# A change to a kernel

A Trainium2 kernel in raw Bass. Each change is traced through the code before it is run; then its result is given, and at the end why.

## The inputs

From the reference program:

~~~python
kernel_name = 'mk_rec_standalone_d1_rec_r8_67ad18'
~~~

The reference program's inputs, by name, type and shape:

~~~text
r_coords: float32 [2048, 10, 2]
r_region_idx: int32 [2048, 10]
r_poi_idx: int32 [2048, 10]
r_car_idx: int32 [2048]
r_week_idx: int32 [2048]
r_time_idx: int32 [2048]
L0_rec_region_tbl: float32 [1250, 8]
L0_rec_poi_tbl: float32 [64, 4]
L0_rec_car_tbl: float32 [62500, 16]
L0_rec_week_tbl: float32 [7, 3]
L0_rec_time_tbl: float32 [1440, 8]
L0_rec_W_rp: float32 [12, 32]
L0_rec_b_rp: float32 [32]
L0_rec_W_co: float32 [2, 8]
L0_rec_b_co: float32 [8]
L0_rec_conv_w: float32 [3, 40, 32]
L0_rec_conv_b: float32 [32]
L0_rec_Wih0: float32 [1024, 59]
L0_rec_Whh0: float32 [1024, 256]
L0_rec_bih0: float32 [1024]
L0_rec_bhh0: float32 [1024]
L0_rec_Wih1: float32 [1024, 256]
L0_rec_Whh1: float32 [1024, 256]
L0_rec_bih1: float32 [1024]
L0_rec_bhh1: float32 [1024]
L0_rec_W1: float32 [256, 512]
L0_rec_b1: float32 [512]
L0_rec_W2: float32 [512, 1024]
L0_rec_b2: float32 [1024]
L0_rec_W3: float32 [1024, 512]
L0_rec_b3: float32 [512]
~~~

## The kernel

This version passes the check below. Parts that the changes do not touch are left out, as marked.

~~~python
from contextlib import ExitStack
import concourse.bass as bass
from concourse import mybir
F32 = mybir.dt.float32
F32R = mybir.dt.float32r
F16 = mybir.dt.float16
BF16 = mybir.dt.bfloat16
I32 = mybir.dt.int32
ALU = mybir.AluOpType
ACT = mybir.ActivationFunctionType
AX = mybir.AxisListType
P = 128
NCOL = 512
GATE_I, GATE_F, GATE_G, GATE_O = range(4)
GATE_ORDER = (GATE_I, GATE_G, GATE_F, GATE_O)
HI, LO = 0, 1
DMA = 16
EXP_ONE = 1 << 23
EXP_MASK = 0x7F800000
EXP_LEAST = 121 * EXP_ONE
SCALE_FROM = (127 + 14 + 127) * EXP_ONE
UNSCALE_BY = 14 * EXP_ONE
class Cell:
    def __init__(self, layer, t, counts, bank0, before, slots=None, first=False, last=False, batch=None,
                 x_part=None):
        self.layer, self.t, self.first, self.last = layer, t, first, last
        self.batch, self.x_part = batch, x_part
        self.left = None
        self.leaves = False
        self.opens_f = layer == 0 and isinstance(t, int) and t == 1
        self.tile, self.half, self.rec, self.split = counts
        self.bank0 = bank0
        self.before = before
        self.read_slot, self.write_slot = slots if slots else ((t + 1) % 2, t % 2)
        self.gates = [g for g in GATE_ORDER if not (first and g == GATE_F)]
    def place(self, j, g):
        return j * len(self.gates) + self.gates.index(g)
    def bank(self, j, g):
        return (self.bank0 + self.place(j, g)) % 4
def stages(eng, nbatch, steps):
# ... lines 41 to 43 left out
    class Base:
        def __init__(self, n):
            self.batch = n
            reg = (lambda v: v) if isinstance(n, int) else snap
            self.tiles, self.halves, self.recs = reg(n * tiles), reg(n * halves), reg(n * (halves - 2))
        def tile(self, t):
            return self.tiles + (8 * t - 2 if t else 0)
        def counts(self, layer, t):
            rec = self.recs + (2 * t - 2 if t else 0)
            return self.tile(t), self.halves + 2 * t, rec, (self.halves if layer == 0 else self.recs) + 2 * t
    def cell(base, layer, t, bank0, before):
        x_part = {(0, 0): 0, (0, 1): 1, (1, 0): 2}.get((layer, t))
        return "cell", Cell(layer, t, base.counts(layer, t), bank0, before, first=(t == 0),
                            last=(layer == 1 and t == last_t), batch=base.batch, x_part=x_part)
    def body(n, following):
        base = Base(n)
        bank = 14 % 4
        yield cell(base, 1, 0, bank, (0, base.tile(2)))
        bank = (bank + 6) % 4
        with eng.Fori(0, steps - 4) as u:
# ... lines 64 to 67 left out
            yield "cell", Cell(0, t, (tile + 8, half + 2, rec + 2, half + 2), bank, (1, tile), slots=(odd, even))
            yield "cell", Cell(1, None, (tile, half, rec, rec + 2), bank, (0, tile + 16), slots=(even, odd))
        yield cell(base, 0, last_t - 1, bank, (1, base.tile(last_t - 2)))
        if following:
            yield "turn", n + 1, 0
            yield "turn", n + 1, 1
            yield "turn_emb", n + 1
        yield cell(base, 1, last_t - 2, bank, (0, base.tile(last_t)))
        yield cell(base, 0, last_t, bank, (1, base.tile(last_t - 1)))
# ... lines 77 to 82 left out
        before = (0, base.tiles + tiles)
        if following:
            yield "emb_gates", n + 1, 1
            after = Base(n + 1)
            opening = cell(after, 0, 0, bank, (1, base.tile(last_t)))
            opening[1].left = upper[1]
            yield opening
            bank = (bank + 6) % 4
            before = (0, after.tile(1))
            yield "emb_gates", n + 1, 2
            yield "conv", n + 1, 1
            yield cell(base, 1, last_t, bank, before)
            yield cell(after, 0, 1, bank, (1, base.tiles + tiles))
        else:
            yield cell(base, 1, last_t, bank, (1, base.tile(last_t)))
        yield "head", n
    assert tiles * 2 % 4 == 0
    base = Base(0)
    yield ("w1",)
    yield ("wx",)
    yield "parts", 0
    yield ("band",)
    yield "w12", 0
    yield ("poi",)
    yield "w12", 1
    yield ("scales",)
    yield "parts", 1
    yield "turn", 0, 0
    yield "conv", 0, 0
    yield "turn_emb", 0
    yield "parts", 2
    yield "emb_gates", 0, 0
    yield "head_weights", 0
    yield "emb_gates", 0, 1
    yield cell(base, 0, 0, 0, None)
    yield "turn", 0, 1
    yield "head_weights", 1
    yield "emb_gates", 0, 2
    yield "conv", 0, 1
    yield "head_weights", 2
    yield cell(base, 0, 1, 6 % 4, (0, base.tile(1)))
    yield ("set_up_done",)
    with eng.Fori(0, nbatch - 1) as n:
        yield from body(n, True)
    yield from body(nbatch - 1, False)
def build(nc, d):
    B, T, _ = d["r_coords"].shape
    REG, D_REG = d["region_tbl"].shape
    POI, D_POI = d["poi_tbl"].shape
    CAR, D_CAR = d["car_tbl"].shape
    WEEK, D_WEEK = d["week_tbl"].shape
    TIME, D_TIME = d["time_tbl"].shape
    D_RP = d["W_rp"].shape[1]
    D_CO = d["W_co"].shape[1]
    TAPS, D_NV, D_CONV = d["conv_w"].shape
    D_FEAT = D_REG + D_POI + 2
    D_EMB = D_CAR + D_WEEK + D_TIME
    D_X = D_CONV + D_EMB
    GATES, H = d["Whh0"].shape
    HK = H // P
    M = GATES // P
    D1, D2, D3 = d["W1"].shape[1], d["W2"].shape[1], d["W3"].shape[1]
    STEPS = T - TAPS + 1
    NB = B // NCOL
    GR = NCOL // P
    TT = P // D_CONV
    CH = STEPS // TT
    WIN = (TT + TAPS - 1)
    KF = WIN * D_FEAT
    Q = 32
    assert HK == 2 and M == 8 and CH == 2 and D_RP + D_CO == D_NV and D_CONV == Q and D_EMB <= Q
    assert POI & (POI - 1) == 0
    with ExitStack() as ctx:
        def sb(name, shape, dt, stack=ctx):
            return stack.enter_context(nc.sbuf_tensor(name, shape, dt))
        def sem(name):
            return ctx.enter_context(nc.semaphore(name))
# ... lines 160 to 162 left out
        idx_wrap = sb("idx_wrap", [P, NB * GR, T], F32)
# ... lines 164 to 166 left out
        emb = sb("emb", [P, GR, 4, Q], F32)
        feat_t = sb("feat_t", [KF, CH, NCOL], F32)
        relu_part = sb("relu_part", [P, NCOL], F32)
        neg_part = sb("neg_part", [P, NCOL], F32)
        tanh_part = sb("tanh_part", [P, NCOL], F32)
        conv_hi = sb("conv_hi", [P, CH, NCOL], F32R)
        conv_lo = sb("conv_lo", [P, CH, NCOL], F32R)
        emb_tanh = sb("emb_tanh", [P, NCOL], F32)
        emb_in = sb("emb_in", [P, NCOL], F32R)
        wx = sb("wx", [3 * Q, GATES], F32R)
        we = sb("we", [P, GATES], F32R)
# ... lines 178 to 181 left out
        conv_bias = sb("conv_bias", [P, 1], F32)
        gate_bias = sb("gate_bias", [P, 2, M], F32)
        unscale = sb("unscale", [P, 2, M], F32)
        ident = sb("ident", [P, P], F32)
        ident16 = sb("ident16", [P, P], F16)
        before_first = sb("before_first", [P, 1], F32)
        with ExitStack() as early:
            poi_all = sb("poi_all", [POI, NCOL * T], I32, early)
            poi_hot = sb("poi_hot", [POI, NCOL * T], BF16, early)
        x_in = sb("x_in", [3 * Q, STEPS, NCOL], F32R)
        emb_gates = sb("emb_gates", [P, M, NCOL], F32)
        with ExitStack() as setup:
            w1_nat = sb("w1_nat", [P, HK, D1], F32, setup)
# ... lines 195 to 198 left out
            PAD = (WIN - 1) * D_FEAT
# ... lines 200 to 204 left out
            poi_tbl = sb("poi_tbl", [POI, D_POI], F32, setup)
            poi_rest = sb("poi_rest", [POI, 2, D_POI], F32, setup)
            poi_part = sb("poi_part", [POI, 3, D_POI], BF16, setup)
            poi_number = sb("poi_number", [POI, 1], F32, setup)
            b2_col = sb("b2_col", [P, D2 // P], F32, setup)
            w_part = sb("w_part", [P, 2, M, H], F16, setup)
            w_nat.extend(sb(f"w_nat{i}", [P, M, H], F32, setup) for i in (1, 2))
            w3 = sb("w3", [P, D2 // P, D3], F32, setup)
            w12_t = sb("w12_t", [P, D2 // P, H + 1], F32, setup)
            b3_row = sb("b3_row", [P, D3], F32, setup)
            bias_in = sb("bias_in", [P, 2, 2, M], F32, setup)
            row_max = sb("row_max", [P, 3, M], F32, setup)
            exp_bits = sb("exp_bits", [P, 2, M], I32, setup)
            row_scale = sb("row_scale", [P, 2, M], F32, setup)
        gates, cell_c, tanh_c, h_part = [], [], [], []
        for layer in range(2):
            gates.append(sb(f"gates{layer}", [P, HK, 4, NCOL], F32))
            cell_c.append(sb(f"cell_c{layer}", [P, HK, NCOL], F32))
            tanh_c.append(sb(f"tanh_c{layer}", [P, HK, NCOL], F32))
            h_part.append(sb(f"h_part{layer}", [P, 2, 2, HK, NCOL], F16))
            if layer == 0:
                h_full = sb("h_full", [P, HK, NCOL], F32)
                ig = sb("ig", [P, HK, NCOL], F32)
        h_last = sb("h_last", [P, 2, HK, NCOL], F32R)
        y = sb("y", [P, GR, D3], F32)
        acc = ctx.enter_context(nc.psum_tensor("acc", [P, 4, NCOL], F32))
        aux = ctx.enter_context(nc.psum_tensor("aux", [P, 4, NCOL], F32))
        idx_in = {k: sem(f"{k}_in") for k in idx_raw}
        coords_in = sem("coords_in")
        poi_all_in, poi_tbl_in = sem("poi_all_in"), sem("poi_tbl_in")
        w_in = [sem(f"w_in{i}") for i in range(3)]
        wx_in = sem("wx_in")
        bias_loaded = sem("bias_loaded")
        proj_in = sem("proj_in")
        w1_in, w2_in, w3_in = sem("w1_in"), sem("w2_in"), sem("w3_in")
# ... lines 240 to 243 left out
        idx_step, idx_ready = sem("idx_step"), sem("idx_ready")
        number_ready = sem("number_ready")
        poi_step, poi_hot_ready, poi_acc, poi_put = sem("poi_step"), sem("poi_hot_ready"), sem("poi_acc"), sem("poi_put")
        coords_put = sem("coords_put")
        emb_copied = sem("emb_copied")
        prep = sem("prep")
        bias_ready = sem("bias_ready")
        wx_scaled, scaled = sem("wx_scaled"), sem("scaled")
        part_hi, part_lo = sem("part_hi"), sem("part_lo")
# ... lines 253 to 262 left out
        conv_acc = sem("conv_acc")
        relu_done, neg_done, tanh_done = sem("relu_done"), sem("neg_done"), sem("tanh_done")
        elu_step, conv_hi_put, conv_lo_put = sem("elu_step"), sem("conv_hi_put"), sem("conv_lo_put")
        x_put = [sem("x0_put"), sem("x1_put"), sem("x2_put")]
        def both(name):
            return [sem(f"{name}{layer}") for layer in range(2)]
        gate_acc, gate_act = both("gate_acc"), both("gate_act")
        gate_sum = sem("gate_sum")
        ig_done, fc_done, c_done, tanh_c_done = both("ig_done"), both("fc_done"), both("c_done"), both("tanh_c_done")
        h_full_done, h_hi_done, h_done = both("h_full_done"), both("h_hi_done"), both("h_done")
        last_step = sem("last_step")
        y_acc, y_put, y_out = sem("y_acc"), sem("y_put"), sem("y_out")
        ahead = 2
        TABLES_FIRST, TABLES = 1, 2
        OWN_STEPS = (WIN, T - WIN)
        tables = {"region": d["region_tbl"], "poi": d["poi_tbl"], "car": d["car_tbl"],
                  "week": d["week_tbl"], "time": d["time_tbl"]}
        EMB_PARTS = [[(j, g, i) for i, g in enumerate((GATE_I, GATE_G, GATE_O))] for j in range(HK)]
        EMB_PARTS.append([(j, GATE_F, 2 * j) for j in range(HK)])
        EMB_BEFORE = (0, 3, 6)
        PART_BANKS = ((0, 1, 2, 3), (1, 2, 1, 2), (0, 1, 0, 1))
        W12_TILES = (range(D2 // P // 2), range(D2 // P // 2, D2 // P))
        HEAD_BANKS = (acc[:, 3, :], aux[:, 3, :], aux[:, 0, :])
        acc_read = (gate_sum, gate_act[1])
        X_DMAS = (3 * DMA, 3 * (TT - 1) * DMA, 3 * TT * DMA)
        def is_first(n):
            return isinstance(n, int) and n == 0
        def rows_count(n, c):
            return (n * TABLES + TABLES_FIRST) * GR * OWN_STEPS[c] * DMA
        block = ctx.enter_context(nc.Block())
        @block.sync
        def _(sp):
            def load(out, src, loaded):
                sp.dma_start(out, src, allow_slow_non_contiguous=True).then_inc(loaded, DMA)
            def load_rows(k):
                load(idx_raw[k][:, :, :].rearrange("p (n g) t -> p n g t", g=GR),
                     d[f"r_{k}_idx"].rearrange("(n p g) t -> p n g t", p=P, g=GR), idx_in[k])
            load_rows("region")
            load(w_nat[0][:, :, :], d["Whh0"].rearrange("(m p) k -> p m k", p=P), w_in[0])
            for k in ("car", "week", "time"):
                load(idx_raw[k][:, :, 0].rearrange("p (n g) -> p n g", g=GR),
                     d[f"r_{k}_idx"].rearrange("(n p g) -> p n g", p=P, g=GR), idx_in[k])
            sp.wait_ge(zeroed, 3)
            wih0 = d["Wih0"].rearrange("(m p) k -> p m k", p=P)
            for q in range(3):
                load(wx_nat[:, :, q * Q:q * Q + D_CONV], wih0[:, :, 0:D_CONV], wx_in)
            for q in range(3, 7):
                load(wx_nat[:, :, q * Q:q * Q + D_EMB], wih0[:, :, D_CONV:D_X], wx_in)
            load(w1_nat[:, :, :], d["W1"].rearrange("(a p) n -> p a n", p=P), w1_in)
            load(w1_t[:, :, H], d["b1"].rearrange("(k p) -> p k", p=P), w1_in)
            load(w2[:, :, :], d["W2"].rearrange("(k p) n -> p k n", p=P), w2_in)
            load(b2_col[:, :], d["b2"].rearrange("(k p) -> p k", p=P), w2_in)
            load(proj_t[0:D_RP, PAD:PAD + D_REG + D_POI], d["W_rp"].rearrange("i o -> o i"), proj_in)
            load(proj_t[D_RP:D_NV, PAD + D_REG + D_POI:PAD + D_FEAT], d["W_co"].rearrange("i o -> o i"), proj_in)
            load(conv_w[:, :, :], d["conv_w"].rearrange("k i o -> i k o"), proj_in)
            load(proj_bias[0:D_RP, 0], d["b_rp"], proj_in)
            load(proj_bias[D_RP:D_NV, 0], d["b_co"], proj_in)
            for k in range(TT):
                load(conv_b[k * D_CONV:(k + 1) * D_CONV, 0], d["conv_b"], proj_in)
            load(poi_all[:, :], d["r_poi_idx"][0:NCOL, :].rearrange("(a b) t -> a (b t)", a=1)
                 .partition_broadcast(POI)[:, 0, :], poi_all_in)
            load(poi_tbl[:, :], d["poi_tbl"], poi_tbl_in)
            load(coords[:, :, :].rearrange("p (n g) x -> p n g x", g=GR),
                 d["r_coords"].rearrange("(n p g) t c -> p n g (t c)", p=P, g=GR), coords_in)
            for layer in range(2):
                for i, k in enumerate(("bih", "bhh")):
                    load(bias_in[:, layer, i, :], d[f"{k}{layer}"].rearrange("(m p) -> p m", p=P), bias_loaded)
            for i, k in ((1, "Wih1"), (2, "Whh1")):
                load(w_nat[i][:, :, :], d[k].rearrange("(m p) k -> p m k", p=P), w_in[i])
            load(w3[:, :, :], d["W3"].rearrange("(k p) n -> p k n", p=P), w3_in)
            load(b3_row[:, :], d["b3"].rearrange("(a n) -> a n", a=1).partition_broadcast(P)[:, 0, :], w3_in)
            load_rows("poi")
            out_rows = d["out"].rearrange("(n p g) o -> p n g o", p=P, g=GR)
            for stage in stages(sp, NB, STEPS):
                kind = stage[0]
                if kind == "conv":
                    n, c = stage[1:]
                    sp.wait_ge(conv_hi_put, n * CH + c + 1)
                    sp.wait_ge(conv_lo_put, n * CH + c + 1)
                    for k in range(TT):
                        t = c * TT + k
                        put = x_put[0 if t == 0 else c + 1]
                        for q, part in enumerate((conv_hi, conv_lo, conv_hi)):
                            sp.dma_start(x_in[q * Q:(q + 1) * Q, t, :].bitcast(F32),
                                         part[k * D_CONV:(k + 1) * D_CONV, c, :].bitcast(F32)).then_inc(put, DMA)
                elif kind == "head":
                    n = stage[1]
                    for g in range(GR):
                        sp.wait_ge(y_put, n * GR + g + 1)
                        sp.dma_start(out_rows[:, n, g, :], y[:, g, :]).then_inc(y_out, DMA)
            sp.wait_ge(y_out, NB * GR * DMA)
        @block.gpsimd
        def _(pool):
# ... lines 356 to 361 left out
            nc.gpsimd.affine_select(out=ident[:, :], in_=ident[:, :], compare_op=ALU.not_equal, fill=1.0,
                                    base=0, pattern=[[-1, P]], channel_multiplier=1).then_inc(ident_ready, 1)
            nc.gpsimd.iota(poi_number[:, :], pattern=[[0, 1]], base=0, channel_multiplier=1,
                           allow_small_or_imprecise_dtypes=True).then_inc(number_ready, 1)
            pool.wait_ge(zeroed, 3)
            for n in range(NB):
# ... lines 368 to 373 left out
                def gather(k, out, g, t, landed):
                    pool.indirect_dma_start(out, None, tables[k],
                                            bass.IndirectOffsetOnAxis(ap=idx[k][:, n * GR + g, t:t + 1], axis=0)
                                            ).then_inc(landed, DMA)
                def gather_steps(c):
                    begin = 0 if c == 0 else OWN_STEPS[0]
                    for g in range(GR):
                        for t in range(begin, begin + OWN_STEPS[c]):
                            gather("region", feat[:, g, t, 0:D_REG], g, t, rows_in[c])
                            if n:
                                gather("poi", feat[:, g, t, D_REG:D_REG + D_POI], g, t, rows_in[c])
# ... lines 385 to 387 left out
                if n == 0:
                    pool.wait_ge(coords_in, DMA)
                nc.gpsimd.tensor_copy(feat[:, :, :, D_REG + D_POI:D_FEAT],
                                      coords[:, n * GR:(n + 1) * GR, :].rearrange("p g (t c) -> p g t c", c=2)
# ... lines 392 to 394 left out
                for g in range(GR):
                    gather("car", emb[:, g, 0, 0:D_CAR], g, 0, emb_rows_in)
                    gather("week", emb[:, g, 0, D_CAR:D_CAR + D_WEEK], g, 0, emb_rows_in)
                    gather("time", emb[:, g, 0, D_CAR + D_WEEK:D_EMB], g, 0, emb_rows_in)
                pool.wait_ge(emb_rows_in, (n + 1) * 3 * GR * DMA)
                nc.gpsimd.tensor_copy(emb[:, :, 1:4, :], emb[:, :, 0, :].unsqueeze(2).to_broadcast([P, GR, 3, Q])
                                      ).then_inc(emb_copied, 1)
                gather_steps(1)
        @block.scalar
        def _(act):
            for stage in stages(act, NB, STEPS):
# ... lines 406 to 417 left out
                elif kind == "w12":
                    act.wait_ge(w2_in, 2 * DMA)
                    for m in W12_TILES[stage[1]]:
                        act.wait_ge(w12_acc, m + 1)
# ... lines 422 to 468 left out
                elif kind == "cell":
                    s = stage[1]
                    layer = s.layer
                    if s.before is None:
                        act.wait_ge(prep, 5)
                        act.wait_ge(bias_ready, 1)
                    for j in range(HK):
                        if layer == 1:
                            act.wait_ge(h_done[1], ahead + s.half + j - 1)
                        for g in s.gates:
                            count = s.tile + s.place(j, g) + 1
                            if layer == 0:
                                act.wait_ge(gate_sum, count)
                                source = gates[0][:, j, g, :]
                            else:
                                act.wait_ge(gate_acc[1], count)
                                source = acc[:, s.bank(j, g), :]
                            m = g * HK + j
                            nc.scalar.activation(gates[layer][:, j, g, :], source,
                                                 ACT.Tanh if g == GATE_G else ACT.Sigmoid,
                                                 bias=gate_bias[:, layer, m:m + 1],
                                                 scale=unscale[:, layer, m:m + 1]).then_inc(gate_act[layer], 1)
                        act.wait_ge(c_done[layer], s.half + j + 1)
# ... lines 492 to 496 left out
        def _(dve):
            nc.vector.memset(before_first[:, :], 0.0).then_inc(h_done[1], ahead)
            def indices(i, k, rows):
                dve.wait_ge(idx_in[k], DMA)
                raw = idx_raw[k]
                wrap = idx_wrap[:, :, 0:raw.shape[2]]
                if i:
                    dve.wait_ge(idx_ready, i)
                nc.vector.tensor_scalar(wrap, raw[:, :, :], 0.0, float(rows), ALU.is_lt, ALU.mult
                                        ).then_inc(idx_step, 1)
                dve.wait_ge(idx_step, 2 * i + 1)
                nc.vector.tensor_tensor(wrap, wrap, raw[:, :, :], ALU.add).then_inc(idx_step, 1)
                dve.wait_ge(idx_step, 2 * i + 2)
                nc.vector.tensor_scalar(idx[k][:, :, :], wrap, 0.0, float(rows - 1), ALU.max, ALU.min
                                        ).then_inc(idx_ready, 1)
            indices(0, "region", REG)
# ... lines 513 to 517 left out
            def row_scales(layer, matrices, steps):
                for i in matrices:
                    dve.wait_ge(w_in[i], DMA)
                    nc.vector.tensor_reduce(row_max[:, i, :], w_nat[i][:, :, :], AX.X, ALU.max,
                                            apply_absolute_value=True).then_inc(prep, 1)
                steps += len(matrices)
                dve.wait_ge(prep, steps)
                if len(matrices) == 2:
                    nc.vector.tensor_tensor(row_max[:, 1, :], row_max[:, 1, :], row_max[:, 2, :], ALU.max
                                            ).then_inc(prep, 1)
                    steps += 1
                    dve.wait_ge(prep, steps)
                bits = exp_bits[:, layer, :]
                nc.vector.tensor_scalar(bits, row_max[:, layer, :].bitcast(I32), EXP_MASK, None,
                                        ALU.bitwise_and).then_inc(prep, 1)
                dve.wait_ge(prep, steps + 1)
                nc.vector.tensor_scalar(bits, bits, float(EXP_LEAST), None, ALU.max).then_inc(prep, 1)
                dve.wait_ge(prep, steps + 2)
                nc.vector.tensor_scalar(row_scale[:, layer, :].bitcast(I32), bits, -1.0, float(SCALE_FROM),
                                        ALU.mult, ALU.add).then_inc(prep, 1)
                nc.vector.tensor_scalar(unscale[:, layer, :].bitcast(I32), bits, float(-UNSCALE_BY), None,
                                        ALU.add).then_inc(prep, 1)
                dve.wait_ge(prep, steps + 4)
            def scale_weights(i):
                layer = 0 if i == 0 else 1
                nc.vector.tensor_tensor(w_nat[i][:, :, :], w_nat[i][:, :, :],
                                        row_scale[:, layer, :].unsqueeze(2).to_broadcast([P, M, H]), ALU.mult
                                        ).then_inc(scaled, 1)
            def low_parts(i):
                dve.wait_ge(part_hi, i + 1)
                nc.vector.tensor_tensor(w_part[:, LO, :, :], w_nat[i][:, :, :], w_part[:, HI, :, :], ALU.subtract
                                        ).then_inc(part_lo, 1)
            row_scales(0, (0,), 0)
            scale_weights(0)
            def add_embeddings(s, j, g):
                dve.wait_ge(gate_acc[0], s.tile + s.place(j, g) + 1)
                nc.vector.tensor_tensor(gates[0][:, j, g, :], acc[:, s.bank(j, g), :], emb_gates[:, g * HK + j, :],
                                        ALU.add).then_inc(gate_sum, 1)
            def sums(s, layer, j):
                dve.wait_ge(emb_gates_put, s.batch * M + EMB_BEFORE[j + 1])
                for g in s.gates:
                    add_embeddings(s, j, g)
            def update_c(s, layer, j):
                tile = s.tile + j * len(s.gates)
                c = cell_c[layer][:, j, :]
                i_gate, f_gate, g_gate = (gates[layer][:, j, g, :] for g in (GATE_I, GATE_F, GATE_G))
                if layer == 0 and not s.first:
                    if s.opens_f:
                        dve.wait_ge(emb_gates_put, (s.batch + 1) * M)
                    for g in s.gates[0:-1]:
                        add_embeddings(s, j, g)
                dve.wait_ge(gate_act[layer], tile + 2)
                if s.first:
                    nc.vector.tensor_tensor(c, i_gate, g_gate, ALU.mult).then_inc(c_done[layer], 1)
                else:
                    nc.vector.tensor_tensor(ig[:, j, :], i_gate, g_gate, ALU.mult).then_inc(ig_done[layer], 1)
                if not s.first:
# ... lines 575 to 579 left out
                    dve.wait_ge(fc_done[layer], s.rec + (j + 1))
                    nc.vector.tensor_tensor(c, c, ig[:, j, :], ALU.add).then_inc(c_done[layer], 1)
            def update_h(s, layer, j):
                split = s.split + j
# ... lines 584 to 586 left out
                if s.last:
# ... lines 588 to 592 left out
                    nc.vector.tensor_tensor(h_last[:, LO, j, :], h_full[:, j, :], h_last[:, HI, j, :].bitcast(F32),
                                            ALU.subtract).then_inc(h_done[layer], 1)
                    return
                hi = h_part[layer][:, s.write_slot, HI, j, :]
# ... lines 597 to 600 left out
                dve.wait_ge(h_hi_done[layer], split + 1)
                nc.vector.tensor_tensor(lo, h_full[:, j, :], hi, ALU.subtract).then_inc(h_done[layer], 1)
            for stage in stages(dve, NB, STEPS):
                kind = stage[0]
                if kind == "wx":
                    dve.wait_ge(wx_in, 7 * DMA)
                    nc.vector.tensor_tensor(wx_nat[:, :, :], wx_nat[:, :, :],
                                            row_scale[:, 0, :].unsqueeze(2).to_broadcast([P, M, 7 * Q]), ALU.mult
                                            ).then_inc(wx_scaled, 1)
                    for b in range(4):
                        out, rows = (wx, 3 * Q) if b < 2 else (we, 4 * Q)
                        cols = slice(b % 2 * NCOL, (b % 2 + 1) * NCOL)
                        bank = (b + 2) % 4
                        dve.wait_ge(wx_hi_put, b + 1)
                        nc.vector.tensor_tensor(out[2 * Q:rows, cols], acc[2 * Q:rows, bank, :],
                                                out[2 * Q:rows, cols].bitcast(F32), ALU.subtract
                                                ).then_inc(wx_lo_put, 1)
                elif kind == "parts":
                    i = stage[1]
                    low_parts(i)
                    if i == 0:
                        dve.wait_ge(bias_loaded, 4 * DMA)
                        nc.vector.tensor_tensor(gate_bias[:, :, :], bias_in[:, :, 0, :], bias_in[:, :, 1, :],
                                                ALU.add).then_inc(bias_ready, 1)
                    if i == 2:
                        indices(4, "poi", POI)
                elif kind == "band":
                    dve.wait_ge(band_acc, 2)
                    nc.vector.tensor_copy(conv_band[:, :], aux[0:KF, 0, 0:P]).then_inc(band_put, 1)
                    nc.vector.tensor_tensor(conv_bias[:, :], aux[:, 1, 0:1], conv_b[:, :], ALU.add).then_inc(band_put, 1)
                elif kind == "poi":
                    dve.wait_ge(poi_all_in, DMA)
                    nc.vector.tensor_scalar(poi_all[:, :], poi_all[:, :], float(-POI), float(POI - 1), ALU.max, ALU.min
                                            ).then_inc(poi_step, 1)
                    dve.wait_ge(poi_step, 1)
                    nc.vector.tensor_scalar(poi_all[:, :], poi_all[:, :], POI - 1, None, ALU.bitwise_and
                                            ).then_inc(poi_step, 1)
                    dve.wait_ge(poi_step, 2)
                    dve.wait_ge(number_ready, 1)
                    nc.vector.tensor_scalar(poi_hot[:, :], poi_all[:, :], poi_number[:, 0:1], None, ALU.is_equal
                                            ).then_inc(poi_hot_ready, 1)
                    dve.wait_ge(poi_tbl_in, DMA)
                    rest = poi_tbl
                    for i in range(3):
                        nc.vector.tensor_copy(poi_part[:, i, :], rest[:, :] if i == 0 else poi_rest[:, i - 1, :]
                                              ).then_inc(poi_hot_ready, 1)
                        if i < 2:
                            dve.wait_ge(poi_hot_ready, i + 2)
                            nc.vector.tensor_tensor(poi_rest[:, i, :], rest[:, :] if i == 0 else poi_rest[:, i - 1, :],
                                                    poi_part[:, i, :], ALU.subtract).then_inc(poi_step, 1)
                            dve.wait_ge(poi_step, i + 3)
                    dve.wait_ge(poi_acc, 1)
                    part_rows = aux[:, 3, 0:GR * T * 3 * D_POI].rearrange("p (r s) -> p r s", s=3 * D_POI)
                    nc.vector.tensor_copy(poi_sum[:, :, :], part_rows[:, :, 2 * D_POI:3 * D_POI]
                                          ).then_inc(poi_step, 1)
                    dve.wait_ge(poi_step, 5)
                    nc.vector.tensor_tensor(poi_sum[:, :, :], poi_sum[:, :, :], part_rows[:, :, D_POI:2 * D_POI],
                                            ALU.add).then_inc(poi_step, 1)
                    dve.wait_ge(poi_step, 6)
                    nc.vector.tensor_tensor(feat[:, :, :, D_REG:D_REG + D_POI],
                                            poi_sum[:, :, :].rearrange("p (g t) f -> p g t f", g=GR),
                                            part_rows[:, :, 0:D_POI].rearrange("p (g t) f -> p g t f", g=GR),
                                            ALU.add).then_inc(poi_put, 1)
                elif kind == "scales":
                    row_scales(1, (1, 2), 5)
                    scale_weights(1)
                    scale_weights(2)
                elif kind == "turn_emb":
                    n = stage[1]
                    dve.wait_ge(emb_act, n + 1)
                    nc.vector.tensor_copy(emb_in[:, :], emb_tanh[:, :]).then_inc(emb_step, 1)
                    dve.wait_ge(emb_step, n + 1)
                    for q in (1, 3):
                        rows = slice(q * Q, (q + 1) * Q)
                        nc.vector.tensor_tensor(emb_in[rows, :], emb_tanh[rows, :], emb_in[rows, :].bitcast(F32),
                                                ALU.subtract).then_inc(emb_ready, 1)
                elif kind == "conv":
                    n, c = stage[1:]
                    chunk = n * CH + c
                    dve.wait_ge(relu_done, chunk + 1)
                    nc.vector.tensor_scalar(neg_part[:, :], aux[:, 3, :], conv_bias[:, 0:1], 0.0,
                                            ALU.add, ALU.min).then_inc(neg_done, 1)
                    dve.wait_ge(tanh_done, chunk + 1)
                    nc.vector.tensor_scalar(neg_part[:, :], tanh_part[:, :], -1.0, 1.0, ALU.mult, ALU.add
                                            ).then_inc(elu_step, 1)
                    dve.wait_ge(elu_step, chunk * 4 + 1)
                    nc.vector.reciprocal(neg_part[:, :], neg_part[:, :]).then_inc(elu_step, 1)
                    dve.wait_ge(elu_step, chunk * 4 + 2)
                    nc.vector.scalar_tensor_tensor(neg_part[:, :], tanh_part[:, :], 2.0, neg_part[:, :],
                                                   ALU.mult, ALU.mult).then_inc(elu_step, 1)
                    dve.wait_ge(elu_step, chunk * 4 + 3)
                    nc.vector.tensor_tensor(relu_part[:, :], relu_part[:, :], neg_part[:, :], ALU.add
                                            ).then_inc(elu_step, 1)
                    dve.wait_ge(elu_step, chunk * 4 + 4)
                    if not is_first(n):
                        for i in ((0, 1) if c == 0 else (2,)):
                            dve.wait_ge(x_put[i], n * X_DMAS[i])
                    nc.vector.tensor_copy(conv_hi[:, c, :], relu_part[:, :]).then_inc(conv_hi_put, 1)
                    dve.wait_ge(conv_hi_put, chunk + 1)
                    nc.vector.tensor_tensor(conv_lo[:, c, :], relu_part[:, :], conv_hi[:, c, :].bitcast(F32),
                                            ALU.subtract).then_inc(conv_lo_put, 1)
                elif kind == "head_weights" and stage[1] < HK:
                    a = stage[1]
                    dve.wait_ge(head_put, a + 1)
                    nc.vector.tensor_tensor(w_head[:, LO, a, :], HEAD_BANKS[a], w_head[:, HI, a, :].bitcast(F32),
                                            ALU.subtract).then_inc(head_low_put, 1)
                elif kind == "head_weights" and stage[1] == HK:
                    dve.wait_ge(head_acc, HK + 1)
                    dve.wait_ge(w3_in, 2 * DMA)
                    nc.vector.tensor_tensor(b_head[:, :], HEAD_BANKS[HK], b3_row[:, :], ALU.add).then_inc(head_put, 1)
                elif kind == "cell":
                    s = stage[1]
                    layer = s.layer
                    if s.first and layer == 0:
                        sums(s, layer, 0)
                        if s.left is not None:
                            update_h(s.left, 1, 1)
                        update_c(s, layer, 0)
# ... lines 719 to 722 left out
                    elif layer == 0:
# ... lines 724 to 726 left out
                        update_h(s, layer, 1)
                    else:
                        update_c(s, layer, 0)
                        update_h(s, layer, 0)
# ... lines 731 to 733 left out
                elif kind == "head":
                    n = stage[1]
                    for g in range(GR):
                        dve.wait_ge(y_acc, n * GR + g + 1)
                        nc.vector.tensor_tensor(y[:, g, :], aux[:, g, :], b_head[:, :], ALU.add
                                                ).then_inc(y_put, 1)
                    if not isinstance(n, int):
                        dve.wait_ge(y_out, (n + 1) * GR * DMA)
        @block.tensor
        def _(pe):
            pe.wait_ge(ident_ready, 1)
            for stage in stages(pe, NB, STEPS):
                kind = stage[0]
                if kind == "w1":
                    pe.wait_ge(w1_in, 2 * DMA)
                    for k in range(D1 // P):
                        for a in range(HK):
# ... lines 751 to 785 left out
                elif kind == "band":
                    pe.wait_ge(part_put, 2)
                    pe.wait_ge(proj_in, (5 + TT) * DMA)
                    for s in range(TT):
                        for k in range(TAPS):
# ... lines 791 to 799 left out
                elif kind == "poi":
                    pe.wait_ge(part_put, 2 * HK)
                    pe.wait_ge(poi_hot_ready, 4)
                    hot = poi_hot[:, :].rearrange("k (p g t) -> k g t p", g=GR, t=T)
                    for g in range(GR):
# ... lines 805 to 809 left out
                elif kind == "w12":
                    pe.wait_ge(w1_put, 2)
                    pe.wait_ge(w2_in, 2 * DMA)
                    pe.wait_ge(wx_lo_put, 4)
                    for m in W12_TILES[stage[1]]:
# ... lines 815 to 869 left out
                elif kind == "head_weights":
                    a = stage[1]
                    if a == 0:
                        pe.wait_ge(w3_in, 2 * DMA)
                        pe.wait_ge(w12_put, 2 * D2 // P)
                    elif a == 1:
                        pe.wait_ge(relu_done, 1)
# ... lines 877 to 885 left out
                elif kind == "cell":
# ... lines 887 to 893 left out
                    for j in range(HK):
                        for g in s.gates:
# ... lines 896 to 917 left out
                            if not s.first:
                                for c in range(HK):
                                    if opens:
                                        pe.wait_ge(h_done[layer], s.half + (c - 1 + (ahead if layer == 1 else 0)))
                                    for a, b in ((HI, HI), (HI, LO), (LO, HI)):
                                        mm = nc.tensor.matmul(bank, wh[:, own_w, a, c, rows],
# ... lines 924 to 937 left out
_PREFIX = "L0_rec_"
_OUT = (2048, 512)
def kernel(**inputs):
# ... lines 941 to 946 left out
    for name, value in inputs.items():
        a = _np.ascontiguousarray(value)
        arrays[f"in_{name}"] = a
        tensors[name.replace(_PREFIX, "")] = nc.dram_tensor(f"in_{name}", a.shape, _mybir.dt.from_np(a.dtype),
                                                            kind="ExternalInput").ap()
    tensors["out"] = nc.dram_tensor("out_0", _OUT, _mybir.dt.from_np(_np.dtype("float32")),
# ... lines 953 to 956 left out
~~~

## The check

Each version is built for the chip and then run in the instruction-level simulator with its race detector on. The run must end, and the outputs must be finite and agree with the reference within bounds. A version can fail by a data race, a semaphore race, a deadlock, NaN or inf, wrong values, a read of memory that it has not written, or a refusal by the build. The simulator fills memory that was never written with NaN and refuses most reads of bytes that still belong to an earlier tile.

## Change 1, to the kernel above

~~~diff
--- before.py
+++ after.py
@@ -103,16 +103,16 @@
     yield "parts", 0
     yield ("band",)
     yield "w12", 0
+    yield ("scales",)
     yield ("poi",)
-    yield "w12", 1
-    yield ("scales",)
     yield "parts", 1
     yield "turn", 0, 0
+    yield "w12", 1
     yield "conv", 0, 0
     yield "turn_emb", 0
+    yield "head_weights", 0
     yield "parts", 2
     yield "emb_gates", 0, 0
-    yield "head_weights", 0
     yield "emb_gates", 0, 1
     yield cell(base, 0, 0, 0, None)
     yield "turn", 0, 1
@@ -281,7 +281,7 @@
         EMB_PARTS.append([(j, GATE_F, 2 * j) for j in range(HK)])
         EMB_BEFORE = (0, 3, 6)
         PART_BANKS = ((0, 1, 2, 3), (1, 2, 1, 2), (0, 1, 0, 1))
-        W12_TILES = (range(D2 // P // 2), range(D2 // P // 2, D2 // P))
+        W12_TILES = (range(D2 // P - 2), range(D2 // P - 2, D2 // P))
         HEAD_BANKS = (acc[:, 3, :], aux[:, 3, :], aux[:, 0, :])
         acc_read = (gate_sum, gate_act[1])
         X_DMAS = (3 * DMA, 3 * (TT - 1) * DMA, 3 * TT * DMA)
@@ -310,6 +310,9 @@
                 load(wx_nat[:, :, q * Q:q * Q + D_EMB], wih0[:, :, D_CONV:D_X], wx_in)
             load(w1_nat[:, :, :], d["W1"].rearrange("(a p) n -> p a n", p=P), w1_in)
             load(w1_t[:, :, H], d["b1"].rearrange("(k p) -> p k", p=P), w1_in)
+            load(poi_all[:, :], d["r_poi_idx"][0:NCOL, :].rearrange("(a b) t -> a (b t)", a=1)
+                 .partition_broadcast(POI)[:, 0, :], poi_all_in)
+            load(poi_tbl[:, :], d["poi_tbl"], poi_tbl_in)
             load(w2[:, :, :], d["W2"].rearrange("(k p) n -> p k n", p=P), w2_in)
             load(b2_col[:, :], d["b2"].rearrange("(k p) -> p k", p=P), w2_in)
             load(proj_t[0:D_RP, PAD:PAD + D_REG + D_POI], d["W_rp"].rearrange("i o -> o i"), proj_in)
@@ -319,9 +322,6 @@
             load(proj_bias[D_RP:D_NV, 0], d["b_co"], proj_in)
             for k in range(TT):
                 load(conv_b[k * D_CONV:(k + 1) * D_CONV, 0], d["conv_b"], proj_in)
-            load(poi_all[:, :], d["r_poi_idx"][0:NCOL, :].rearrange("(a b) t -> a (b t)", a=1)
-                 .partition_broadcast(POI)[:, 0, :], poi_all_in)
-            load(poi_tbl[:, :], d["poi_tbl"], poi_tbl_in)
             load(coords[:, :, :].rearrange("p (n g) x -> p n g x", g=GR),
                  d["r_coords"].rearrange("(n p g) t c -> p n g (t c)", p=P, g=GR), coords_in)
             for layer in range(2):
@@ -549,6 +549,27 @@
                                         ).then_inc(part_lo, 1)
             row_scales(0, (0,), 0)
             scale_weights(0)
+            def poi_one_hot():
+                dve.wait_ge(poi_all_in, DMA)
+                nc.vector.tensor_scalar(poi_all[:, :], poi_all[:, :], float(-POI), float(POI - 1), ALU.max, ALU.min
+                                        ).then_inc(poi_step, 1)
+                dve.wait_ge(poi_step, 1)
+                nc.vector.tensor_scalar(poi_all[:, :], poi_all[:, :], POI - 1, None, ALU.bitwise_and
+                                        ).then_inc(poi_step, 1)
+                dve.wait_ge(poi_step, 2)
+                dve.wait_ge(number_ready, 1)
+                nc.vector.tensor_scalar(poi_hot[:, :], poi_all[:, :], poi_number[:, 0:1], None, ALU.is_equal
+                                        ).then_inc(poi_hot_ready, 1)
+                dve.wait_ge(poi_tbl_in, DMA)
+                rest = poi_tbl
+                for k in range(3):
+                    nc.vector.tensor_copy(poi_part[:, k, :], rest[:, :] if k == 0 else poi_rest[:, k - 1, :]
+                                          ).then_inc(poi_hot_ready, 1)
+                    if k < 2:
+                        dve.wait_ge(poi_hot_ready, k + 2)
+                        nc.vector.tensor_tensor(poi_rest[:, k, :], rest[:, :] if k == 0 else poi_rest[:, k - 1, :],
+                                                poi_part[:, k, :], ALU.subtract).then_inc(poi_step, 1)
+                        dve.wait_ge(poi_step, k + 3)
             def add_embeddings(s, j, g):
                 dve.wait_ge(gate_acc[0], s.tile + s.place(j, g) + 1)
                 nc.vector.tensor_tensor(gates[0][:, j, g, :], acc[:, s.bank(j, g), :], emb_gates[:, g * HK + j, :],
@@ -619,9 +640,7 @@
                     i = stage[1]
                     low_parts(i)
                     if i == 0:
-                        dve.wait_ge(bias_loaded, 4 * DMA)
-                        nc.vector.tensor_tensor(gate_bias[:, :, :], bias_in[:, :, 0, :], bias_in[:, :, 1, :],
-                                                ALU.add).then_inc(bias_ready, 1)
+                        poi_one_hot()
                     if i == 2:
                         indices(4, "poi", POI)
                 elif kind == "band":
@@ -629,26 +648,6 @@
                     nc.vector.tensor_copy(conv_band[:, :], aux[0:KF, 0, 0:P]).then_inc(band_put, 1)
                     nc.vector.tensor_tensor(conv_bias[:, :], aux[:, 1, 0:1], conv_b[:, :], ALU.add).then_inc(band_put, 1)
                 elif kind == "poi":
-                    dve.wait_ge(poi_all_in, DMA)
-                    nc.vector.tensor_scalar(poi_all[:, :], poi_all[:, :], float(-POI), float(POI - 1), ALU.max, ALU.min
-                                            ).then_inc(poi_step, 1)
-                    dve.wait_ge(poi_step, 1)
-                    nc.vector.tensor_scalar(poi_all[:, :], poi_all[:, :], POI - 1, None, ALU.bitwise_and
-                                            ).then_inc(poi_step, 1)
-                    dve.wait_ge(poi_step, 2)
-                    dve.wait_ge(number_ready, 1)
-                    nc.vector.tensor_scalar(poi_hot[:, :], poi_all[:, :], poi_number[:, 0:1], None, ALU.is_equal
-                                            ).then_inc(poi_hot_ready, 1)
-                    dve.wait_ge(poi_tbl_in, DMA)
-                    rest = poi_tbl
-                    for i in range(3):
-                        nc.vector.tensor_copy(poi_part[:, i, :], rest[:, :] if i == 0 else poi_rest[:, i - 1, :]
-                                              ).then_inc(poi_hot_ready, 1)
-                        if i < 2:
-                            dve.wait_ge(poi_hot_ready, i + 2)
-                            nc.vector.tensor_tensor(poi_rest[:, i, :], rest[:, :] if i == 0 else poi_rest[:, i - 1, :],
-                                                    poi_part[:, i, :], ALU.subtract).then_inc(poi_step, 1)
-                            dve.wait_ge(poi_step, i + 3)
                     dve.wait_ge(poi_acc, 1)
                     part_rows = aux[:, 3, 0:GR * T * 3 * D_POI].rearrange("p (r s) -> p r s", s=3 * D_POI)
                     nc.vector.tensor_copy(poi_sum[:, :, :], part_rows[:, :, 2 * D_POI:3 * D_POI]
@@ -665,6 +664,9 @@
                     row_scales(1, (1, 2), 5)
                     scale_weights(1)
                     scale_weights(2)
+                    dve.wait_ge(bias_loaded, 4 * DMA)
+                    nc.vector.tensor_tensor(gate_bias[:, :, :], bias_in[:, :, 0, :], bias_in[:, :, 1, :],
+                                            ALU.add).then_inc(bias_ready, 1)
                 elif kind == "turn_emb":
                     n = stage[1]
                     dve.wait_ge(emb_act, n + 1)
~~~

### Trace

**Step 1: the hunks.**
- H1, `stages`: set-up becomes `band`, `w12 0`, `scales`, `poi`, `parts 1`, `turn 0 0`, `w12 1`, `conv 0 0`, `turn_emb 0`, `head_weights 0`, `parts 2`, `emb_gates 0 0`. Every engine but Pool walks this list.
- H2, `W12_TILES`: the first range ends at `D2 // P - 2` instead of `D2 // P // 2`. Semaphores `w12_acc`, `w12_put`.
- H3 and H4, `sp`: the loads of `poi_all` and `poi_tbl` move ahead of `w2`. Semaphores `poi_all_in`, `poi_tbl_in`.
- H5, new DVE helper `poi_one_hot`: `poi_all`, `poi_hot`, `poi_part`, `poi_rest`, `poi_number`; semaphores `poi_step`, `poi_hot_ready`.
- H6, `parts` with i == 0 calls the helper; the `gate_bias` addition leaves.
- H7, `poi` keeps only the part after `poi_acc`.
- H8, `scales` gains the `bias_loaded` wait and the `gate_bias` addition.

**Step 2: H1, is a wait cycle possible?** DVE order is now wx, low_parts(0), one-hot, band, scales, poi, low_parts(1), conv, turn_emb, head_weights 0, low_parts(2). `low_parts(0)` waits `part_hi` 1, which ACT gives in its own `parts 0`. Apart from DVE's own `poi_step` and `poi_hot_ready`, the one-hot waits only on DMAs from `sp` and on `number_ready` from the Pool iota. The `sp` loads before the stage loop have one wait, `zeroed` 3, and the Pool increments of `number_ready` stand before its loop. `scales` waits `w_in[1]`, `w_in[2]` and `bias_loaded`, all issued unconditionally. DVE `poi` waits `poi_acc` 1; PE reaches `poi` after `w12 0`, which needs ACT, and ACT in `w12` waits `w2_in` and `w12_acc`. Nothing printed there waits for a later DVE stage.

**Step 3: head_weights 0 before parts 2.** DVE waits `head_put` 1. PE first waits `w3_in` and `pe.wait_ge(w12_put, 2 * D2 // P)`. ACT finishes `w12 1` before `conv 0 0`, hence before `head_weights 0`, so that count can be reached. DVE then goes to `part_hi` 3, from ACT's later `parts 2`. All the engines that walk the list hold the same order, and no printed wait points forward.

**Step 4: H2, coverage of the tiles.** The ranges are 0..K-3 and K-2..K-1 for K = `D2 // P`. Together they cover every m once, in order. For K = 4 they equal the old ranges; for K = 8 they are six and two. ACT's `act.wait_ge(w12_acc, m + 1)` is counted by m, so the split point cannot alter it. K is 1024 // 128 = 8 by the printed shape of `W2`; `w12_t` is sized by it and either split stays inside.

**Step 5: PSUM banks under the new order.** `PART_BANKS` is (0,1,2,3), (1,2,1,2), (0,1,0,1); `HEAD_BANKS[0]` is acc 3. DVE reads acc 3 in `head_weights 0`, and parts 2 has banks 0 and 1 in that table, so those two are disjoint. The first cell may write acc 3 through `bank(j, g)`: place 3 with bank0 0. DVE's own `head_low_put` precedes its cell stage. The PE wait that orders the bank write stands in the omitted lines 887 to 893, and this pair already stood in this relative order. Which banks `w12` and `turn` use is left out (lines 815 to 869), so whether `w12 1` can meet a reader of `turn 0 0` cannot be decided here. The Trainium skill's PSUM page requires cross-engine accesses to one bank and quadrant to be ordered, so this stays the open risk. The printed PE waits of `w12` are `w1_put`, `w2_in` and `wx_lo_put` 4, all still met.

**Step 6: aux 3.** DVE `poi` reads `aux[:, 3, ...]` after `poi_acc` 1. The next printed user is DVE `conv`, which reads aux 3 after `relu_done` 1. The PE write between them depends on feat transposed by `turn`, whose relation to `poi` is unchanged. DVE completes the `poi_put` addition earlier in the same order; no printed line takes that dependency away.

**Step 7: H5, semaphore counts.** `poi_step`: clamp 1, wait 1; mask 2, wait 2; k=0 subtract 3, wait 3; k=1 subtract 4, wait 4. In `poi`: copy 5, wait 5; add 6, wait 6. `poi_hot_ready`: one-hot 1, copy 2 with wait 2, copy 3 with wait 3, last copy 4. PE `pe.wait_ge(poi_hot_ready, 4)` is exact. The other stages printed in between touch neither semaphore. The Trainium skill's Vector page says same-engine read-after-write needs a wait; each such pair in the helper has one. The k=2 copy reads `poi_rest[:, 1]` after `poi_step` 4.

**Step 8: does the earlier one-hot land on live bytes?** `poi_all` and `poi_hot` are in the `early` stack, so `x_in`, `emb_gates` and possibly the head of `setup` reuse them. With TT = 4 and CH = 2, STEPS is 8, so `x_in` is 16384 and `emb_gates` 16384, together 32768 bytes. The early pair takes 3072·T, 30720 for T = 10. The later tenants come afterwards: `x_in` is written by `sp` after `conv_hi_put` 1, which DVE raises after `poi_acc`, and `emb_gates` is filled in its own stage, after PE `poi`. If T were 12 and STEPS still 8, `poi_hot` would end at 36864 and reach `w1_nat`. Its reader is PE `w1`, and PE matmuls complete in order before those of `wx`; DVE has passed `wx_hi_put` 4, which follows PE `wx`. `poi_all` alone would be 24576 bytes, so the earlier DMA stays clear of setup tensors.

**Step 9: setup tensors against the cells.** `gates0` and its neighbours reuse the `setup` bytes. `w12 1` is later than before, so could its reads of weights or `b2_col` meet a DVE gate write? PE `head_weights 0` waits for all `w12_put`, PE then reaches the cell, and DVE writes `gates[0]` only after `gate_acc[0]`. That closes both PE and ACT reads.

**Step 10: H6 and H8, the bias.** `gate_bias` is needed first by ACT at `act.wait_ge(bias_ready, 1)` in the first cell. DVE adds it in `scales`, well before. The wait `bias_loaded` 4·DMA travelled with it, and `bias_in` is not overwritten earlier. `row_scales(1, (1, 2), 5)` still starts from `prep` 5: reduce, mask, max, scale and unscale of layer 0. Its waits become 7, 8, 9, 10, 12.

**Step 11: scales before poi.** `scaled` still rises 1, 2, 3 in the same order. `w_nat[1]` and `w_nat[2]` are separate tensors from the POI buffers in `setup`, so neither order disturbs the other.

**Step 12: H3, H4, H7 and operands.** The DMA destinations are the same, each with its own semaphore, so queue order decides nothing. The operands keep their engine and dtypes: the int32 mask, the bf16 hot matrix and the fp32 pointer scalar. `rest` is now defined inside the helper, and `poi` no longer names it.

**Step 13: weighing.** No printed line yields a fault. The riskiest new access is `w12 1` writing PSUM right after `turn 0 0`; its bank wait is left out. The riskiest printed one is the early write of `poi_hot`, closed by `dve.wait_ge(wx_hi_put, b + 1)`. The forecast is a pass, with a PSUM race as the leading alternative.

Verdict before the run: it passes the check (chance of passing: 70 in 100).

### Result

The version passed the check.

## Why change 1 passed

A near version failed with a data race:

~~~text
RaceCondition: Single-core race (core 0)
READ(idx_wrap) without proper synchronization with prior op WRITE(idx_wrap) which is DVE instruction #66, but this READ is only synchronized with DVE instructions through #61.
Prior Instruction I-2181 : DVE TensorScalarPtr wait:S[idx_ready]>=4 out=[dt.float32@idx_wrap_set:[[160, 128], [1, 160]]] in=[dt.int32@poi_raw_set:[[160, 128], [1, 160]], 0, 64] op0=AluOpType.is_lt reverse0=False op1=AluOpType.mult reverse1=False apply_transpose=False is_tensor_scalar_addr=False is_scalar_tensor_tensor=False is_tensor_tensor_scan=False negate_second_output=False  update:S[idx_step]++1
[cut]
~~~

From that version to this one (the hunks that bear on the fault; 2 others are left out):

~~~diff
--- before.py
+++ after.py
@@ -550,4 +550,25 @@
             row_scales(0, (0,), 0)
             scale_weights(0)
+            def poi_one_hot():
+                dve.wait_ge(poi_all_in, DMA)
+                nc.vector.tensor_scalar(poi_all[:, :], poi_all[:, :], float(-POI), float(POI - 1), ALU.max, ALU.min
+                                        ).then_inc(poi_step, 1)
+                dve.wait_ge(poi_step, 1)
+                nc.vector.tensor_scalar(poi_all[:, :], poi_all[:, :], POI - 1, None, ALU.bitwise_and
+                                        ).then_inc(poi_step, 1)
+                dve.wait_ge(poi_step, 2)
+                dve.wait_ge(number_ready, 1)
+                nc.vector.tensor_scalar(poi_hot[:, :], poi_all[:, :], poi_number[:, 0:1], None, ALU.is_equal
+                                        ).then_inc(poi_hot_ready, 1)
+                dve.wait_ge(poi_tbl_in, DMA)
+                rest = poi_tbl
+                for k in range(3):
+                    nc.vector.tensor_copy(poi_part[:, k, :], rest[:, :] if k == 0 else poi_rest[:, k - 1, :]
+                                          ).then_inc(poi_hot_ready, 1)
+                    if k < 2:
+                        dve.wait_ge(poi_hot_ready, k + 2)
+                        nc.vector.tensor_tensor(poi_rest[:, k, :], rest[:, :] if k == 0 else poi_rest[:, k - 1, :],
+                                                poi_part[:, k, :], ALU.subtract).then_inc(poi_step, 1)
+                        dve.wait_ge(poi_step, k + 3)
             def add_embeddings(s, j, g):
                 dve.wait_ge(gate_acc[0], s.tile + s.place(j, g) + 1)
@@ -620,24 +641,5 @@
                     low_parts(i)
                     if i == 0:
-                        dve.wait_ge(poi_all_in, DMA)
-                        nc.vector.tensor_scalar(poi_all[:, :], poi_all[:, :], float(-POI), float(POI - 1), ALU.max, ALU.min
-                                                ).then_inc(poi_step, 1)
-                        dve.wait_ge(poi_step, 1)
-                        nc.vector.tensor_scalar(poi_all[:, :], poi_all[:, :], POI - 1, None, ALU.bitwise_and
-                                                ).then_inc(poi_step, 1)
-                        dve.wait_ge(poi_step, 2)
-                        dve.wait_ge(number_ready, 1)
-                        nc.vector.tensor_scalar(poi_hot[:, :], poi_all[:, :], poi_number[:, 0:1], None, ALU.is_equal
-                                                ).then_inc(poi_hot_ready, 1)
-                        dve.wait_ge(poi_tbl_in, DMA)
-                        rest = poi_tbl
-                        for i in range(3):
-                            nc.vector.tensor_copy(poi_part[:, i, :], rest[:, :] if i == 0 else poi_rest[:, i - 1, :]
-                                                  ).then_inc(poi_hot_ready, 1)
-                            if i < 2:
-                                dve.wait_ge(poi_hot_ready, i + 2)
-                                nc.vector.tensor_tensor(poi_rest[:, i, :], rest[:, :] if i == 0 else poi_rest[:, i - 1, :],
-                                                        poi_part[:, i, :], ALU.subtract).then_inc(poi_step, 1)
-                                dve.wait_ge(poi_step, i + 3)
+                        poi_one_hot()
                     if i == 2:
                         indices(4, "poi", POI)
~~~

In `parts`, `i = stage[1]` also decides `if i == 2: indices(4, "poi", POI)`. Python loops rebind their variable in the enclosing function, so inlined one-hot code can change that test. `poi_one_hot()` is a separate function and its loops use `k`, so `i` stays 0 in `parts 0` and `indices(4, ...)` is emitted once.

In the near version, `for i in range(3)` sat inside `if i == 0:` and left `i` at 2. The next test then emitted `indices(4, ...)` in `parts 0`, and `parts 2` emitted it again. If the omitted lines hold calls 1 to 3, the first extra call takes `idx_step` to 10. In the second call `dve.wait_ge(idx_step, 2 * i + 1)` asks for 9, already met, so the ADD reads `idx_wrap` before anything orders it after the new write. The message names that write: the `is_lt` op on `poi_raw` with `wait:S[idx_ready]>=4`, DVE #66, while the read is ordered only through #61. Likely it is the second call: about 33 DVE instructions precede the first extra call and about 64 the second, assuming the omitted calls.

The deciding rule is from the code (Python scope, monotone semaphore counts). The Trainium skill's Vector page adds that a same-engine read-after-write needs a wait. The kernel before the change had its `for i` in the `poi` branch, where no later test of `i` follows.

On a chip. No chip run of this version is shown, and a pass in the simulator leaves that open.

The trace in hindsight. The forecast was right. Steps 7 and 10 carried it, with exact `poi_step`, `poi_hot_ready` and `prep` counts. No step asked whether the moved loop could change `i` before `if i == 2`, the one place where a near version broke; step 12 only remarked on `rest`.

Step 13 is false where it calls the early `poi_hot` write the riskiest printed access, "closed by `dve.wait_ge(wx_hi_put, b + 1)`": there is no overlap for that wait to close. The message's 160 elements with NB·GR = 16 give T = 10, so the pair ends at 30720, below 32768, and reaches no `setup` tensor.

Step 5 rested on left-out lines 815 to 869; the pass settles its PSUM doubt for the simulator only.

To carry over. When a block with its own loop is moved into a branch that later tests a variable, check whether the loop rebinds it. A block emitted twice meets its absolute semaphore waits with counts from the first time.
